# A change to a kernel

A Trainium2 kernel in Tile for eight cores. Each change is traced through the code before it is run; then its result is given, and at the end why.

## The inputs

From the reference program:

~~~python
kernel_name = 'mk_xattn_ffn_d1_seqx_r4_42dba7'
~~~

The reference program's inputs, by name, type and shape, before any split over the cores:

~~~text
x: bfloat16 [4, 512, 512]
ctx_2048: bfloat16 [4, 512, 512]
L0_xattn_q_w: bfloat16 [512, 2048]
L0_xattn_q_b: bfloat16 [2048]
L0_xattn_k_w: bfloat16 [512, 2048]
L0_xattn_k_b: bfloat16 [2048]
L0_xattn_v_w: bfloat16 [512, 2048]
L0_xattn_v_b: bfloat16 [2048]
L0_xattn_ki_w: bfloat16 [512, 2048]
L0_xattn_ki_b: bfloat16 [2048]
L0_xattn_vi_w: bfloat16 [512, 2048]
L0_xattn_vi_b: bfloat16 [2048]
L0_xattn_o_w: bfloat16 [2048, 512]
L0_xattn_o_b: bfloat16 [512]
L0_xattn_nq_s: bfloat16 [2048]
L0_xattn_nkt_s: bfloat16 [2048]
L0_xattn_nki_s: bfloat16 [2048]
L0_ffn_w1: bfloat16 [1408, 512]
L0_ffn_w2: bfloat16 [512, 1408]
L0_ffn_w3: bfloat16 [1408, 512]
~~~

## The kernel

This version passes the check below.

~~~python
import math
from contextlib import ExitStack
import concourse.bass as bass
import concourse.tile as tile
from concourse import mybir
from concourse.libnrt import (
    PhysicalAddress,
    get_dma_mask_from_physical,
    logical_to_physical_core_id,
)
BF = mybir.dt.bfloat16
F32 = mybir.dt.float32
ALU = mybir.AluOpType
ACT = mybir.ActivationFunctionType
AX = mybir.AxisListType
ET = mybir.EngineType
P = 128
NH = 8
MAGIC = 12582912.0
GROUP = [list(range(8))]
def input_shard_spec():
    pair = ("core_a", "core_b")
    every = ("core_a", "core_b", "hbm")
    spec = {
        "x": (pair, None, None),
        "ctx_2048": (pair, None, None),
        "L0_xattn_o_w": ("hbm", None),
        "L0_ffn_w1": (every, None),
        "L0_ffn_w3": (every, None),
        "L0_ffn_w2": (every, None),
    }
    for n in ("q", "k", "v", "ki", "vi"):
        spec[f"L0_xattn_{n}_w"] = (None, "hbm")
        spec[f"L0_xattn_{n}_b"] = ("hbm",)
    for n in ("nq_s", "nkt_s", "nki_s"):
        spec[f"L0_xattn_{n}"] = ("hbm",)
    return spec
def _target(arm, rank):
    base = arm.logical - arm.logical % 8
    phys = logical_to_physical_core_id(base + rank, arm.node_id_4)
    pa = PhysicalAddress.from_phys(phys, node_id=arm.node_id_4)
    return pa, get_dma_mask_from_physical(int(arm) % 128, phys)
def kernel(tc, ins, outs):
    nc = tc.nc
    with ExitStack() as es:
        _body(tc, nc, ins, outs[0], es)
def _body(tc, nc, ins, out, es):
    x = ins["x"]
    ctx = ins["ctx_2048"]
    W = {n: ins[f"L0_xattn_{n}_w"] for n in ("q", "k", "v", "ki", "vi", "o")}
    w1, w2, w3 = ins["L0_ffn_w1"], ins["L0_ffn_w2"], ins["L0_ffn_w3"]
    hh = nc.sync.partition_id() & 1
    cp = es.enter_context(tc.sbuf_pool(name="const", bufs=1))
    wp = es.enter_context(tc.sbuf_pool(name="work", bufs=2))
    absr = cp.tile([1, 8, 4], F32, name="absr")
    wall = cp.tile([P, 8, 2112], BF, name="wall")
    ssr = cp.tile([P, 8], F32, name="ssr")
    colr = cp.tile([P, 4], F32, name="colr")
    por = [cp.tile([P, 512], F32, name=f"por{i}") for i in range(2)]
    fin = [cp.tile([P, 7, 256], BF, name=f"fin{i}") for i in range(4)]
    es.enter_context(tc.manual_schedule(engines={ET.PE, ET.Activation, ET.DVE, ET.Pool}))
    ones = cp.tile([P, P], BF, name="ones")
    nc.vector.memset(ones[:], 1.0)
    zeros = cp.tile([P, 8], BF, name="zeros")
    nc.vector.memset(zeros[:], 0.0)
    ident = cp.tile([P, P], BF, name="ident")
    nc.gpsimd.memset(ident[:], 0.0)
    nc.gpsimd.affine_select(
        out=ident[:], in_=ident[:], compare_op=ALU.not_equal, fill=1.0,
        base=0, pattern=[[-1, P]], channel_multiplier=1)
    onesf = cp.tile([P, P], F32, name="onesf")
    nc.vector.memset(onesf[:], 1.0)
    epsb = cp.tile([P, 4], F32, name="epsb")
    nc.vector.memset(epsb[:, 0:1], 1e-5)
    nc.vector.memset(epsb[:, 1:2], 2048 * 1e-6)
    nc.vector.memset(epsb[:, 2:3], math.log(2048.0 / math.sqrt(128.0)))
    nc.vector.memset(epsb[:, 3:4], -MAGIC)
    mhalf = cp.tile([P, 1], F32, name="mhalf")
    nc.vector.memset(mhalf[:], -0.5)
    ind = cp.tile([P, 4, 2], BF, name="ind")
    nc.vector.memset(ind[:, 0:2, 0:1], 1.0)
    nc.vector.memset(ind[:, 0:2, 1:2], 0.0)
    nc.vector.memset(ind[:, 2:4, 0:1], 0.0)
    nc.vector.memset(ind[:, 2:4, 1:2], 1.0)
    nc.vector.memset(ind[0:1, 2, 0:1], 1.0)
    nc.vector.memset(ind[0:1, 2, 1:2], 0.0)
    for f in fin[:3]:
        nc.vector.memset(f[:], 0.0)
    nc.scalar.preload_act_table_set("natural_log_exp_and_others")
    vec = cp.tile([64, P], BF, name="vec")
    for i, n in ((2, "ki_b"), (5, "nq_s"), (7, "nki_s"), (1, "k_b"), (6, "nkt_s"),
                 (0, "q_b"), (3, "v_b"), (4, "vi_b")):
        (nc.scalar if i in (2, 5, 7, 1) else nc.gpsimd).dma_start(
            out=vec[8 * i:8 * i + 8, :],
            in_=ins[f"L0_xattn_{n}"].rearrange("(h p) -> h p", p=P))
    cx = cp.tile([P, 4, 512], BF, name="cx", tag="cx")
    for i in range(2):
        nc.sync.dma_start(
            out=cx[:, 2 * i:2 * i + 2, :],
            in_=ctx[0, i * 256:(i + 1) * 256].rearrange("(t p) d -> p t d", p=P))
    wt = {}
    def loadw(n, a, b):
        if n not in wt:
            wt[n] = cp.tile([P, 4, 1024], BF, name=f"w{n}", tag=f"w{n}")
        nc.sync.dma_start(out=wt[n][:, :, a:b], in_=W[n].rearrange("(c p) n -> p c n", p=P)[:, :, a:b])
    xs = cp.tile([P, 4, 512], BF, name="xs")
    for i, off in ((0, hh * 256), (1, 256 - hh * 256)):
        nc.sync.dma_start(
            out=xs[:].rearrange("p (t s) d -> p s t d", s=2)[:, i],
            in_=x[0, bass.ds(off, 256), :].rearrange("(t p) d -> p t d", p=P))
    for a, b in ((0, 256), (256, 512), (512, 1024)):
        loadw("ki", a, b)
        loadw("k", a, b)
    loadw("q", 0, 512)
    loadw("q", 512, 1024)
    n1 = cp.tile([P, 2, 512], BF, name="n1")
    n3 = cp.tile([P, 2, 512], BF, name="n3")
    n2 = cp.tile([64, 1408], BF, name="n2")
    nc.sync.dma_start(out=n1[:, 0, :], in_=w1[0:128, :])
    nc.sync.dma_start(out=n1[0:48, 1, :], in_=w1[128:176, :])
    nc.sync.dma_start(out=n3[:, 0, :], in_=w3[0:128, :])
    nc.sync.dma_start(out=n3[0:48, 1, :], in_=w3[128:176, :])
    nc.sync.dma_start(out=n2[:], in_=w2[:, :])
    for n in ("vi", "v"):
        loadw(n, 0, 512)
        loadw(n, 512, 1024)
    ow = cp.tile([P, NH, 512], BF, name="ow")
    nc.sync.dma_start(out=ow[:], in_=W["o"].rearrange("(h p) n -> p h n", p=P))
    ob = cp.tile([P, 512], BF, name="ob")
    nc.sync.dma_start(out=ob[:], in_=ins["L0_xattn_o_b"][:].partition_broadcast(P))
    kT = cp.tile([P, NH, 512], BF, name="kT", tag="kT")
    qT = cp.tile([P, NH, 512], BF, name="qT")
    aT = cp.tile([P, NH, 512], BF, name="aT")
    sso = cp.tile([P, 8], F32, name="sso")
    cT = cp.tile([P, 4, 512], BF, name="cT", tag="cT")
    xT = cp.tile([P, 4, 512], BF, name="xT", tag="xT")
    vA = cp.tile([P, 3, NH, 129], BF, name="vA")
    vM = cp.tile([P, NH, 258], BF, name="vM")
    mean = cp.tile([P, 4], F32, name="mean")
    mean127 = cp.tile([P, 4], F32, name="mean127")
    wr = cp.tile([P, 2112], BF, name="wr")
    wm = cp.tile([P, 2112], BF, name="wm")
    xb = cp.tile([P, 2, 512], F32, name="xb", tag="xn")
    nc.gpsimd.memset(fin[3][:], 0.0)
    nc.gpsimd.memset(vA[:, :, :, 128:129], 1.0)
    nc.gpsimd.memset(vM[:, :, 0:129], 0.0)
    nc.gpsimd.memset(vM[0:1, :, 128:129], 1.0)
    nc.gpsimd.memset(vM[:, :, 257:258], 1.0)
    nc.gpsimd.memset(vM[0:1, :, 257:258], 0.0)
    cc = es.enter_context(tc.collective(
        replica_groups=GROUP,
        shared_outs=[absr[:], wall[:], ssr[:], colr[:]] + [b[:] for b in por + fin],
        sems=10,
    ))
    s_abs, s_w, s_ss, s_col, s_p0, s_p1, *s_fin = cc.sems
    s_po = (s_p0, s_p1)
    def to_pair(buf_out, buf_in, sem):
        for arm in tc.SwitchCoreId([ET.Pool], n=128):
            pa, mask = _target(arm, (arm.logical % 8) ^ 1)
            cc.remote_dma(
                buf_out, buf_in, remote_sem=sem, pid=pa.pnc,
                routing_id=pa.rid, dma_engine_mask=mask,
            )
    def from_pair(buf_out, sem):
        cc.wait_inc(sem, 16, acquire=[buf_out])
    def to_rank0(i, buf_in):
        for arm in tc.SwitchCoreId([ET.Pool], n=128):
            me = arm.logical % 8
            if me:
                pa, mask = _target(arm, 0)
                cc.remote_dma(fin[i][:, me - 1, :], buf_in, remote_sem=s_fin[i], pid=pa.pnc,
                              routing_id=pa.rid, dma_engine_mask=mask)
            else:
                total = sum(
                    bin(get_dma_mask_from_physical(
                        logical_to_physical_core_id(arm.logical + r, arm.node_id_4),
                        int(arm) % 128)).count("1")
                    for r in range(1, 8))
                cc.wait_inc(s_fin[i], total, acquire=[fin[i][:]])
    def stats(src, dst):
        st = wp.tile([P, 6], F32, name="bst")
        nc.vector.bn_stats(st[:], src)
        nc.vector.bn_aggr(dst, st[:])
    with tc.psum_pool(name="ps1", bufs=1, reuse_waits="tile") as pp:
        def bank(name="mm"):
            return pp.tile([P, 512], F32, name=name, tag="mm", bufs=5)
        def tbank(shape, name):
            return pp.tile(shape, BF, name=name, tag="tp", bufs=2)
        def transpose_tokens(src, dst, t, pt, evac=None):
            for c in range(4):
                nc.tensor.transpose(pt[:, c, :], src[:, t, c * P:(c + 1) * P], ident[:])
            evac = evac or (nc.vector.tensor_copy if t % 2 else nc.scalar.copy)
            evac(dst[:, :, t * P:(t + 1) * P], pt[:])
        warm = pp.tile([P, P], F32, name="warm", tag="ss", bufs=1)
        def keep_warm(n):
            for i in range(n):
                nc.tensor.matmul(warm[:], ones[:], ones[:], start=True, stop=True)
        keep_warm(26)
        for t in range(4):
            transpose_tokens(cx, cT, t, pp.tile([P, 4, P], BF, name="ptc", tag="mm", bufs=5))
        keep_warm(14)
        pv = tbank([P, 64], "pv")
        nc.tensor.transpose(pv[:], vec[:], ident[0:64, 0:64])
        vecT = cp.tile([P, 8, 8], F32, name="vecT")
        nc.vector.tensor_copy(vecT[:].rearrange("p a b -> p (a b)"), pv[:])
        QB, KB, KIB = vecT[:, 0], vecT[:, 1], vecT[:, 2]
        vb = cp.tile([P, 8], F32, name="vb")
        sk = cp.tile([P, 3, 8], F32, name="sk")
        nc.vector.tensor_mul(sk[:, 0], vecT[:, 5], vecT[:, 7])
        nc.vector.tensor_mul(sk[:, 1], vecT[:, 5], vecT[:, 6])
        nc.vector.tensor_mul(sk[:, 2], sk[:, 1], vecT[:, 1])
        nc.vector.tensor_add(vb[:], vecT[:, 3], vecT[:, 4])
        xn = cp.tile([P, 4, 512], BF, name="xn", tag="xn")
        mv1 = cp.tile([P, 4, 2], F32, name="mv1")
        rs1 = cp.tile([P, 4], F32, name="rs1")
        sqs = {}
        pss = pp.tile([P, 8], F32, name="pss", tag="ss", bufs=1)
        nc.tensor.matmul(pss[:], ones[:], zeros[:], start=True, stop=False, skip_group_check=True)
        def proj_k(h):
            ps = bank()
            hs = slice(h * P, (h + 1) * P)
            for c in range(4):
                nc.tensor.matmul(ps[:, 0:257], wt["ki"][:, c, hs], cT[:, c, 0:257],
                                 start=c == 0, stop=c == 3)
            for c in range(4):
                nc.tensor.matmul(ps[:, 257:512], wt["k"][:, c, hs], cT[:, c, 257:512],
                                 start=c == 0, stop=c == 3)
            sq = wp.tile([P, 512], BF, name="sq", bufs=5)
            nc.scalar.activation(sq[:, 0:257], ps[:, 0:257], ACT.Square, bias=KIB[:, h:h + 1])
            nc.scalar.activation(sq[:, 257:512], ps[:, 257:512], ACT.Square, bias=KB[:, h:h + 1])
            if h < 5:
                nc.scalar.activation(kT[:, h, 257:512], ps[:, 257:512], ACT.Identity,
                                     bias=sk[:, 2, h:h + 1], scale=sk[:, 1, h:h + 1])
            if h == 0:
                for t in range(4):
                    stats(xs[:, t, :], mv1[:, t, :])
            nc.vector.tensor_scalar(kT[:, h, 0:257], ps[:, 0:257], KIB[:, h:h + 1],
                                    sk[:, 0, h:h + 1], ALU.add, ALU.mult)
            if h >= 5:
                nc.vector.tensor_scalar(kT[:, h, 257:512], ps[:, 257:512], KB[:, h:h + 1],
                                        sk[:, 1, h:h + 1], ALU.add, ALU.mult)
            sqs[h] = sq
        def proj_q(h):
            ps = bank()
            hs = slice(h * P, (h + 1) * P)
            for c in range(4):
                nc.tensor.matmul(ps[:], wt["q"][:, c, hs], xT[:, c, :], start=c == 0, stop=c == 3)
            sq = wp.tile([P, 512], BF, name="sq", bufs=5)
            nc.scalar.activation(sq[:], ps[:], ACT.Square, bias=QB[:, h:h + 1])
            nc.vector.tensor_scalar(qT[:, h, :], ps[:], QB[:, h:h + 1], None, ALU.add)
            sqs[h] = sq
        def sumsq(h, o):
            for t in range(4):
                nc.tensor.matmul(pss[:, o + t:o + t + 1], sqs[h][:, t * P:(t + 1) * P], ones[:, 0:1],
                                 start=False, stop=h == NH - 1, skip_group_check=True)
        cen = cp.tile([P, 4, 512], BF, name="cen", tag="cx")
        cmb = cp.tile([P, 4, 3], BF, name="cmb")
        def token_means():
            pm = bank("pm")
            for c in range(4):
                for t in range(4):
                    nc.tensor.matmul(pm[:, 2 * c:2 * c + 2], cx[:, t, c * P:(c + 1) * P], ind[:, t, :],
                                     start=t == 0, stop=t == 3)
            pmv = pm[:, 0:8].rearrange("p (c k) -> p c k", k=2)
            nc.vector.tensor_scalar(cmb[:, :, 0], pmv[:, :, 0], 1.0 / 257, None, ALU.mult)
            nc.vector.tensor_scalar(cmb[:, :, 2], pmv[:, :, 1], 1.0 / 255, None, ALU.mult)
        def centre(c):
            for j, (a, b) in enumerate(((0, 257), (257, 512))):
                nc.vector.tensor_scalar(cen[:, c, a:b], cT[:, c, a:b], cmb[:, c, 2 * j:2 * j + 1],
                                        None, ALU.subtract)
        def weight_transpose(k):
            if k < 2:
                src = (n1, n3)[k]
                pt = tbank([P, 4, 176], "ptw")
                for c in range(4):
                    nc.tensor.transpose(pt[:, c, 0:128], src[:, 0, c * P:(c + 1) * P], ident[:])
                    nc.tensor.transpose(pt[:, c, 128:176], src[0:48, 1, c * P:(c + 1) * P], ident[0:48, 0:48])
            else:
                pt = tbank([P, 11, 64], "ptw2")
                for j in range(11):
                    nc.tensor.transpose(pt[:, j, :], n2[:, j * P:(j + 1) * P], ident[0:64, 0:64])
            nc.scalar.activation(wm[:, k * 704:(k + 1) * 704], pt[:].rearrange("p c f -> p (c f)"),
                                 ACT.Abs, accum_out=ab[:, k:k + 1])
            nc.vector.tensor_copy(wr[:, k * 704:(k + 1) * 704], pt[:].rearrange("p c f -> p (c f)"))
        ab = cp.tile([P, 4], F32, name="ab")
        abo = cp.tile([1, 4], F32, name="abo")
        nc.vector.memset(ab[:], 0.0)
        LAG = 3
        for h in range(NH):
            proj_k(h)
            if h >= LAG:
                sumsq(h - LAG, 0)
            if h == 1:
                token_means()
            if h == 1:
                nc.scalar.activation(rs1[:], mv1[:, :, 1], ACT.Ln, bias=epsb[:, 0:1])
                nc.scalar.activation(rs1[:], rs1[:], ACT.Exp, scale=-0.5)
                for t, eng in ((0, nc.vector), (2, nc.gpsimd), (1, nc.vector), (3, nc.gpsimd)):
                    eng.tensor_scalar(
                        xn[:, t, :], xs[:, t, :], mv1[:, t, 0:1], rs1[:, t:t + 1], ALU.subtract, ALU.mult)
            if h >= 4:
                transpose_tokens(xn, xT, h - 4, tbank([P, 4, P], "pt"))
        thr = cp.tile([P, 4], F32, name="thr")
        nthr = cp.tile([P, 4], F32, name="nthr")
        def share_mean():
            pab = bank("pab")
            nc.tensor.matmul(pab[:, 0:4], onesf[:], ab[:], start=True, stop=True)
            nc.vector.tensor_copy(abo[:], pab[0:1, 0:4])
            inc = cc.remote_dma_broadcast_einops(absr[:], abo[:], remote_sem=s_abs, repeat="R p f -> S p R f")
            cc.wait_inc(s_abs, inc, acquire=[absr[:]])
        def thresholds():
            pam = bank("pam")
            nc.tensor.matmul(pam[:, 0:32], onesf[0:1, :], absr[:].rearrange("p r f -> p (r f)"),
                             start=True, stop=True)
            nc.vector.tensor_reduce(mean[:], pam[:, 0:32].rearrange("p (r f) -> p f r", f=4), AX.X, ALU.add)
            nc.vector.tensor_scalar(mean[:], mean[:], 1.0 / (1408 * 512), 1e-5, ALU.mult, ALU.max)
            nc.vector.tensor_scalar(thr[:], mean[:], 0.5 * (1 + 2.0 ** -20), None, ALU.mult)
            nc.vector.tensor_scalar(nthr[:], mean[:], -0.5 * (1 + 2.0 ** -20), None, ALU.mult)
            nc.vector.tensor_scalar(mean127[:], mean[:], 0.5 / 127.0, None, ALU.mult)
        def ternary(k):
            ks = slice(k * 704, (k + 1) * 704)
            nc.scalar.activation(wm[:, ks], wr[:, ks], ACT.Sign, bias=nthr[:, k:k + 1])
            nc.scalar.activation(wr[:, ks], wr[:, ks], ACT.Sign, bias=thr[:, k:k + 1])
            nc.gpsimd.tensor_tensor(wm[:, ks], wm[:, ks], wr[:, ks], ALU.add)
        for h in range(NH):
            proj_q(h)
            if h == 0:
                for k in range(NH - LAG, NH):
                    sumsq(k, 0)
            if h >= LAG:
                sumsq(h - LAG, 4)
            if h in (1, 2, 3):
                weight_transpose(h - 1)
            if h == 6:
                share_mean()
            if 1 <= h < 5:
                centre(h - 1)
            if h == 5:
                nc.vector.tensor_copy(cmb[:, :, 1:2], cen[:, :, 256:257])
                nc.vector.memset(cen[:, :, 256:257], 0.0)
        pc = bank("pc")
        def const_values(n, a, b):
            o = 0 if n == "vi" else 16
            w = b - a
            for h in range(NH):
                hs = slice(h * P, (h + 1) * P)
                for c in range(4):
                    nc.tensor.matmul(pc[:, o + w * h:o + w * h + w], wt[n][:, c, hs], cmb[:, c, a:b],
                                     start=c == 0, stop=c == 3)
        def proj_v(t):
            n = "vi" if t < 2 else "v"
            dst = (vA[:, 0, :, 0:128], vA[:, 1, :, 0:128], vM[:, :, 129:257], vA[:, 2, :, 0:128])[t]
            for hf in range(2):
                ps = bank()
                for c in range(4):
                    nc.tensor.matmul(ps[:], cen[:, c, t * P:(t + 1) * P],
                                     wt[n][:, c, hf * 512:(hf + 1) * 512], start=c == 0, stop=c == 3)
                src = ps[:].rearrange("p (b d) -> p b d", d=P)
                (nc.scalar.copy if hf else nc.vector.tensor_copy)(dst[:, hf * 4:hf * 4 + 4], src)
        sumsq(NH - 3, 4)
        sumsq(NH - 2, 4)
        const_values("vi", 0, 2)
        sumsq(NH - 1, 4)
        own_ss = cp.tile([P, 8], F32, name="own_ss")
        nc.vector.tensor_copy(sso[:, 0:4], pss[:, 0:4])
        nc.vector.tensor_copy(sso[:, 4:8:2], pss[:, 5:8:2])
        nc.vector.tensor_copy(sso[:, 5:8:2], pss[:, 4:8:2])
        to_pair(ssr[:], sso[:], s_ss)
        nc.vector.tensor_copy(own_ss[:], pss[:])
        from_pair(ssr[:], s_ss)
        pcv = pc[:, 0:16].rearrange("p (h k) -> p h k", k=2)
        cv = cp.tile([P, 8], F32, name="cv")
        v256 = cp.tile([P, 8], BF, name="v256")
        nc.vector.tensor_copy(v256[:], pcv[:, :, 1])
        proj_v(0)
        for i in range(2):
            p8 = bank("p8")
            for h in range(4):
                nc.tensor.matmul(p8[0:1, h * P:(h + 1) * P], v256[:, 4 * i + h:4 * i + h + 1], ident[:],
                                 start=True, stop=True)
            nc.scalar.copy(vM[0:1, 4 * i:4 * i + 4, 0:128],
                           p8[0:1, :].rearrange("p (h d) -> p h d", d=P))
        const_values("v", 2, 3)
        rt = cp.tile([P, 8], F32, name="rt")
        rb = cp.tile([P, 2, 512], BF, name="rb")
        dg = cp.tile([P, 8, P], BF, name="dg")
        nc.vector.tensor_add(rt[:], ssr[:], own_ss[:])
        nc.scalar.activation(rt[:], rt[:], ACT.Ln, bias=epsb[:, 1:2])
        nc.scalar.activation(rt[:], rt[:], ACT.Exp, scale=-0.5)
        for t in range(8):
            nc.vector.tensor_scalar(dg[:, t, :], ident[:], rt[:, t:t + 1], None, ALU.mult)
        proj_v(1)
        thresholds()
        for i in range(2):
            pb = bank("pb")
            for t in range(4):
                nc.tensor.matmul(pb[:, t * P:(t + 1) * P], ones[:], dg[:, 4 * i + t, :], start=True, stop=True)
            nc.scalar.copy(rb[:, i, :], pb[:])
        def scale_qk(eng, h):
            eng.tensor_tensor(kT[:, h, :], kT[:, h, :], rb[:, 0, :], ALU.mult)
            eng.tensor_tensor(qT[:, h, :], qT[:, h, :], rb[:, 1, :], ALU.mult)
        for h in range(6, NH):
            scale_qk(nc.gpsimd, h)
        scale_qk(nc.vector, 0)
        ternary(0)
        proj_v(2)
        scale_qk(nc.vector, 1)
        ternary(1)
        proj_v(3)
        ternary(2)
        scale_qk(nc.vector, 2)
        nc.vector.tensor_add(cv[:], vb[:], pcv[:, :, 0])
        nc.vector.tensor_add(cv[:], cv[:], pc[:, 16:24])
        chl = cp.tile([P, 8, 2], BF, name="chl")
        nc.vector.tensor_copy(chl[:, :, 0], cv[:])
        nc.vector.tensor_sub(chl[:, :, 1], cv[:], chl[:, :, 0])
        for h in range(3, 6):
            scale_qk(nc.vector, h)
    escale = 2048.0 / math.sqrt(128.0)
    rec = cp.tile([P, NH, 4, 2], F32, name="rec")
    x2 = cp.tile([P, 2, 512], F32, name="x2", tag="cx")
    poo = cp.tile([P, 2, 512], F32, name="poo", tag="wki")
    xcs = cp.tile([P, 2, 512], F32, name="xcs", tag="xT")
    xqs = cp.tile([P, 2, 2, 512], BF, name="xqs", tag="cT")
    am = cp.tile([P, 2], F32, name="am")
    st4 = cp.tile([P, 2, 4], F32, name="st4")
    sqj = cp.tile([P, 512], BF, name="sqj")
    mx = cp.tile([P, 2], F32, name="mx")
    qsc = cp.tile([P, 2], F32, name="qsc")
    sc = cp.tile([P, 2, 2], F32, name="sc")
    def flip(pt, u, evac=nc.scalar.copy):
        h, half = u % NH, u // NH
        for qc in range(2):
            nc.tensor.transpose(pt[:, qc, :], ohs[u][:, qc, :], ident[:])
        evac(aT[:, h, half * 256:half * 256 + 256], pt[:, 0:2].rearrange("p t q -> p (t q)"))
    def oproj(ps, s, heads=range(NH)):
        for h in heads:
            nc.tensor.matmul(ps, aT[:, h, s * P:(s + 1) * P], ow[:, h, :],
                             start=h == 0, stop=h == NH - 1)
    def send_partial(t, ps):
        nc.scalar.copy(poo[:, t, :], ps)
        to_pair(por[t][:], poo[:, t, :], s_po[t])
        from_pair(por[t][:], s_po[t])
    def chain0():
        xt, xc = x2[:, 0, :], xcs[:, 0, :]
        mv, rs = st4[:, 0, 0:2], st4[:, 0, 3:4]
        a, q = am[:, 0:1], qsc[:, 0:1]
        nc.gpsimd.tensor_tensor(xt, xt, por[0][:], ALU.add)
        yield
        stats(xt, mv)
        nc.gpsimd.tensor_scalar(rs, mv[:, 1:2], 1e-5, None, ALU.add)
        nc.gpsimd.tensor_tensor(rs, rs, mhalf[:], ALU.pow)
        yield
        nc.vector.tensor_scalar(xc, xt, mv[:, 0:1], None, ALU.subtract)
        nc.vector.tensor_reduce(mx[:, 0:1], xc, AX.X, ALU.max, apply_absolute_value=True)
        nc.vector.tensor_scalar(a, mx[:, 0:1], rs, 1e-5, ALU.mult, ALU.max)
        nc.vector.reciprocal(q, a)
        nc.vector.tensor_scalar(q, q, rs, 127.0, ALU.mult, ALU.mult)
        nc.vector.tensor_scalar(xc, xc, q, MAGIC, ALU.mult, ALU.add)
        nc.vector.tensor_scalar(xqs[:, 0, 0, :], xc, MAGIC, None, ALU.subtract)
        nc.vector.tensor_scalar(sc[:, 0, :], mean127[:, 0:2], a, None, ALU.mult)
        yield
    def chain(t):
        xt, xc = x2[:, t, :], xcs[:, t, :]
        sm, nm, ssx, rs = (st4[:, t, i:i + 1] for i in range(4))
        a, q = am[:, t:t + 1], qsc[:, t:t + 1]
        nc.vector.scalar_tensor_tensor(xt, xt, 0.0, por[t][:], ALU.add, ALU.add, accum_out=sm)
        yield
        nc.vector.tensor_scalar(nm, sm, -1.0 / 512, None, ALU.mult)
        nc.vector.tensor_scalar(xc, xt, nm, None, ALU.add)
        nc.scalar.activation(sqj[:], xt, ACT.Square, bias=nm, accum_out=ssx)
        nc.gpsimd.tensor_scalar(rs, ssx, 1.0 / 512, 1e-5, ALU.mult, ALU.add)
        nc.gpsimd.tensor_tensor(rs, rs, mhalf[:], ALU.pow)
        nc.vector.tensor_reduce(mx[:, t:t + 1], xc, AX.X, ALU.max, apply_absolute_value=True)
        yield
        nc.vector.tensor_scalar(a, mx[:, t:t + 1], rs, 1e-5, ALU.mult, ALU.max)
        nc.vector.reciprocal(q, a)
        nc.vector.tensor_scalar(q, q, rs, 127.0, ALU.mult, ALU.mult)
        nc.vector.tensor_scalar(xc, xc, q, MAGIC, ALU.mult, ALU.add)
        nc.vector.tensor_scalar(xqs[:, 0, t, :], xc, MAGIC, None, ALU.subtract)
        nc.vector.tensor_scalar(sc[:, t, :], mean127[:, 0:2], a, None, ALU.mult)
        yield
    PTs, ohs, late = {}, {}, []
    def finish_values():
        if late:
            o, v, r, a = late.pop()
            nc.vector.scalar_tensor_tensor(o, v, r, a, ALU.mult, ALU.add)
    NU = 2 * NH
    with tc.psum_pool(name="ps2", bufs=1, reuse_waits="tile") as pp:
        def scores(u):
            h, half = u % NH, u // NH
            PTs[u] = wp.tile([P, 4, 256], BF, name="PT", bufs=3)
            s2 = pp.tile([P, 4, 256], F32, name="s2", tag="s", bufs=2)
            for kc in range(4):
                nc.tensor.matmul(s2[:, kc, :], kT[:, h, kc * P:(kc + 1) * P],
                                 qT[:, h, half * 256:half * 256 + 256], start=True, stop=True)
            nc.scalar.activation(PTs[u][:], s2[:], ACT.Exp, scale=escale)
        def values(u, qc):
            h, half = u % NH, u // NH
            if qc == 0:
                ohs[u] = wp.tile([P, 2, P], BF, name="oh", bufs=4)
            PT = PTs[u]
            qs = slice(qc * P, (qc + 1) * P)
            av = pp.tile([P, 512], F32, name="av", tag="av", bufs=3)
            mm = lambda o, k, v, **kw: nc.tensor.matmul(o, PT[:, k, qs], v, skip_group_check=True, **kw)
            mm(av[:, 0:258], 2, vM[:, h, :], start=True, stop=False)
            mm(av[:, 0:129], 0, vA[:, 0, h, :], start=False, stop=False)
            mm(av[:, 0:129], 1, vA[:, 1, h, :], start=False, stop=False)
            mm(av[:, 129:258], 3, vA[:, 2, h, :], start=False, stop=True)
            avv = av[:, 0:258].rearrange("p (a b) -> p a b", a=2)
            r = rec[:, h, 2 * half + qc, :]
            nc.vector.reciprocal(r, avv[:, :, 128])
            finish_values()
            tmp = wp.tile([P, P], F32, name="tmp", bufs=3)
            nc.vector.tensor_scalar(tmp[:], avv[:, 0, 0:128], r[:, 0:1], None, ALU.mult)
            late.append((ohs[u][:, qc, :], avv[:, 1, 0:128], r[:, 1:2], tmp[:]))
        def small(name):
            return pp.tile([P, 512], F32, name=name, tag="av", bufs=3)
        col = cp.tile([P, 4], F32, name="col")
        hl = cp.tile([P, 2, 4], BF, name="hl")
        def const_col():
            pr = small("pr")
            for j in range(4):
                for h in range(NH):
                    nc.tensor.matmul(pr[:, 2 * j:2 * j + 2], ow[:, h, j * P:(j + 1) * P], chl[:, h, :],
                                     start=h == 0, stop=h == NH - 1)
            prs = cp.tile([P, 8], F32, name="prs")
            nc.vector.tensor_copy(prs[:], pr[:, 0:8])
            prv = prs[:].rearrange("p (j k) -> p j k", k=2)
            nc.vector.tensor_add(col[:], prv[:, :, 0], prv[:, :, 1])
            to_pair(colr[:], col[:], s_col)
            from_pair(colr[:], s_col)
            return cc.remote_dma_broadcast_einops(wall[:], wm[:], remote_sem=s_w, repeat="R p f -> S p R f")
        def const_row():
            pr2 = small("pr2")
            for j in range(4):
                for k in range(2):
                    nc.tensor.matmul(pr2[:, j * P:(j + 1) * P], hl[:, k, j:j + 1].to_broadcast([P, P]),
                                     ident[:], start=k == 0, stop=k == 1)
            crow = cp.tile([P, 512], F32, name="crow")
            nc.scalar.copy(crow[:], pr2[:])
            nc.gpsimd.tensor_tensor(crow[:], crow[:], ob[:], ALU.add)
            for t in range(2):
                nc.gpsimd.tensor_tensor(xb[:, t, :], xs[:, 2 * t, :], crow[:], ALU.add)
        def const_split():
            nc.vector.tensor_add(col[:], col[:], colr[:])
            nc.vector.tensor_copy(hl[:, 0, :], col[:])
            nc.vector.tensor_sub(hl[:, 1, :], col[:], hl[:, 0, :])
        scores(0)
        ch0 = chain0()
        for u in range(NU):
            if u + 1 < NU:
                scores(u + 1)
            if u + 2 == NU:
                nc.scalar.preload_act_table_set("silu_and_others")
            values(u, 0)
            if u > 1:
                pt = pp.tile([P, 2, P], BF, name="pt", tag="tp", bufs=1)
                flip(pt, u - 2, nc.vector.tensor_copy if u == NU - 1 else nc.scalar.copy)
            values(u, 1)
            if u == 1:
                inc_w = const_col()
            if u == 5:
                const_split()
            if u == 6:
                const_row()
                cc.wait_inc(s_w, inc_w, acquire=[wall[:]])
            if u == NH + 1:
                pA = small("pA")
                oproj(pA[:], 1)
                send_partial(0, pA[:])
            if u == NH + 2:
                pB = small("pB")
                oproj(pB[:], 0)
                nc.vector.tensor_add(x2[:, 0, :], xb[:, 0, :], pB[:])
            if u in (11, 14):
                next(ch0)
        finish_values()
    with tc.psum_pool(name="ps3", bufs=1, reuse_waits="tile") as pp:
        def bank(name="mm"):
            return pp.tile([P, 512], F32, name=name, tag="mm", bufs=6)
        def tbank(shape, name):
            return pp.tile(shape, BF, name=name, tag="tp", bufs=2)
        yos = cp.tile([P, 2, 512], BF, name="yos", tag="kT")
        xqTs = {}
        def transpose_in(t):
            pt = tbank([P, 4, P], "pt")
            for c in range(4):
                nc.tensor.transpose(pt[:, c, :], xqs[:, 0, t, c * P:(c + 1) * P], ident[:])
            xqT = xqs[:, 1, t, :].rearrange("p (c q) -> p c q", q=P)
            nc.scalar.copy(xqT, pt[:])
            xqTs[t] = xqT
        hus, hms, hqs, gs = {}, {}, {}, {}
        def up_mm(t, nb):
            rr = slice(2 * nb, 2 * nb + 2)
            g1, g3 = bank("g1"), bank("g3")
            for g, o in ((g1, 0), (g3, 704)):
                for c in range(4):
                    nc.tensor.matmul(g[:, 0:352], xqTs[t][:, c, :],
                                     wall[:, rr, o + c * 176:o + (c + 1) * 176],
                                     start=c == 0, stop=c == 3)
            if nb == 0:
                hus[t] = cp.tile([P, 1408], F32, name="hu", tag=("wv", "wk")[t])
                hms[t] = wp.tile([P, 4], F32, name="hm")
            gs[t, nb] = g1, g3
        def up_silu(t, nb):
            g1, g3 = gs[t, nb]
            sl = wp.tile([P, 352], F32, name="sl", bufs=3)
            nc.scalar.activation(sl[:], g1[:, 0:352], ACT.Silu, scale=sc[:, t, 0:1])
            gs[t, nb] = sl, g3
        def up_mul(t, nb):
            sl, g3 = gs[t, nb]
            nc.vector.tensor_mul(hus[t][:, nb * 352:(nb + 1) * 352], sl[:], g3[:, 0:352])
        def up_max(t, nb):
            hslice = hus[t][:, nb * 352:(nb + 1) * 352]
            nc.vector.tensor_reduce(hms[t][:, nb:nb + 1], hslice, AX.X, ALU.max, apply_absolute_value=True)
        cos = {}
        def chain_mid(t):
            hu = hus[t]
            ha = wp.tile([P, 1], F32, name="ha")
            hs = wp.tile([P, 1], F32, name="hs")
            co = wp.tile([P, 1], F32, name="co")
            nc.vector.tensor_reduce(ha[:], hms[t][:], AX.X, ALU.max)
            nc.vector.tensor_scalar(ha[:], ha[:], sc[:, t, 1:2], 1e-5, ALU.mult, ALU.max)
            nc.vector.reciprocal(hs[:], ha[:])
            nc.vector.tensor_scalar(hs[:], hs[:], sc[:, t, 1:2], 127.0, ALU.mult, ALU.mult)
            hq = cp.tile([P, 1408], BF, name="hq", tag=("wq", "wvi")[t])
            for i, (a, b) in enumerate(((0, 512), (512, 1024), (1024, 1408))):
                nc.vector.tensor_scalar(hu[:, a:b], hu[:, a:b], hs[:], MAGIC, ALU.mult, ALU.add)
                if t and i != 1:
                    nc.vector.tensor_scalar(hq[:, a:b], hu[:, a:b], MAGIC, None, ALU.subtract)
                elif t:
                    nc.scalar.activation(hq[:, a:b], hu[:, a:b], ACT.Identity, bias=epsb[:, 3:4])
            nc.vector.tensor_mul(co[:], ha[:], mean127[:, 2:3])
            cos[t] = co
            hqs[t] = hq
        def late_round(a, b):
            nc.scalar.activation(hqs[0][:, a:b], hus[0][:, a:b], ACT.Identity, bias=epsb[:, 3:4])
        hqTs = cp.tile([P, 2, 11, P], BF, name="hqTs")
        def transpose_mid(t):
            for a, b in ((0, 4), (4, 8), (8, 11)):
                pt = tbank([P, 4, P], "pth")
                for j in range(a, b):
                    nc.tensor.transpose(pt[:, j - a, :], hqs[t][:, j * P:(j + 1) * P], ident[:])
                nc.scalar.copy(hqTs[:, t, a:b, :], pt[:, 0:b - a, :])
        outv = out[:].flatten_outer_dims().rearrange("(r t p) d -> t p r d", t=2, p=P)
        def down(t, i, a, b):
            py = bank("py")
            for j in range(11):
                nc.tensor.matmul(
                    py[:, 0:b - a], hqTs[:, t, j, :],
                    wall[:, a // 64:b // 64, 1408 + j * 64:1408 + (j + 1) * 64],
                    start=j == 0, stop=j == 10)
            yo = yos[:, t, a:b]
            nc.vector.scalar_tensor_tensor(yo, py[:, 0:b - a], cos[t][:], x2[:, t, a:b], ALU.mult, ALU.add)
            to_rank0(i, yo)
            stores.append((t, i, a, b))
        stores = []
        flip(tbank([P, 4, P], "pt"), NU - 2, nc.vector.tensor_copy)
        pC = bank("pC")
        oproj(pC[:], 3, range(4))
        flip(tbank([P, 4, P], "pt"), NU - 1, nc.vector.tensor_copy)
        next(ch0)
        oproj(pC[:], 3, range(4, NH))
        send_partial(1, pC[:])
        pD = bank("pD")
        oproj(pD[:], 2)
        transpose_in(0)
        nc.vector.tensor_add(x2[:, 1, :], xb[:, 1, :], pD[:])
        ch1 = chain(1)
        next(ch1)
        up_mm(0, 0)
        up_silu(0, 0)
        next(ch1)
        up_mul(0, 0)
        up_mm(0, 1)
        up_silu(0, 1)
        next(ch1)
        up_mul(0, 1)
        up_max(0, 0)
        up_mm(0, 2)
        up_silu(0, 2)
        up_mul(0, 2)
        up_max(0, 1)
        transpose_in(1)
        up_mm(0, 3)
        up_silu(0, 3)
        up_mul(0, 3)
        up_max(0, 2)
        up_max(0, 3)
        chain_mid(0)
        for nb in range(4):
            up_mm(1, nb)
            up_silu(1, nb)
            if nb < 3:
                late_round((0, 512, 1024)[nb], (512, 1024, 1408)[nb])
            up_mul(1, nb)
            if nb:
                up_max(1, nb - 1)
        up_max(1, 3)
        transpose_mid(0)
        chain_mid(1)
        down(0, 0, 0, 256)
        down(0, 1, 256, 512)
        transpose_mid(1)
        down(1, 2, 0, 256)
        down(1, 3, 256, 512)
        for arm in tc.SwitchCoreId([ET.SP], n=128):
            if arm.logical % 8 == 0:
                for t, i, a, b in stores:
                    nc.sync.dma_start(out=outv[t, :, 0, a:b], in_=yos[:, t, a:b])
                    nc.sync.dma_start(out=outv[t, :, 1:8, a:b], in_=fin[i][:])
~~~

## The check

Each version is built for the chip and then run in the instruction-level simulator with its race detector on. The run must end, and the outputs must be finite and agree with the reference within bounds. A version can fail by a data race, a semaphore race, a deadlock, NaN or inf, wrong values, a read of memory that it has not written, or a refusal by the build. The simulator fills memory that was never written with NaN and refuses most reads of bytes that still belong to an earlier tile. Tile gives a tile its slot at its first write; tiles of one tag take their slots in the order in which the code first writes them, while other ready work may be reordered; a deadlock over slots is found when the kernel is built.

## Change 1, to the kernel above

~~~diff
--- before.py
+++ after.py
@@ -17,6 +17,7 @@
 P = 128
 NH = 8
 MAGIC = 12582912.0
+SAFE = 70.0
 GROUP = [list(range(8))]
 def input_shard_spec():
     pair = ("core_a", "core_b")
@@ -61,7 +62,7 @@
     es.enter_context(tc.manual_schedule(engines={ET.PE, ET.Activation, ET.DVE, ET.Pool}))
     ones = cp.tile([P, P], BF, name="ones")
     nc.vector.memset(ones[:], 1.0)
-    zeros = cp.tile([P, 8], BF, name="zeros")
+    zeros = cp.tile([P, 64], BF, name="zeros")
     nc.vector.memset(zeros[:], 0.0)
     ident = cp.tile([P, P], BF, name="ident")
     nc.gpsimd.memset(ident[:], 0.0)
@@ -205,17 +206,20 @@
         nc.vector.tensor_copy(vecT[:].rearrange("p a b -> p (a b)"), pv[:])
         QB, KB, KIB = vecT[:, 0], vecT[:, 1], vecT[:, 2]
         vb = cp.tile([P, 8], F32, name="vb")
+        bnd = cp.tile([P, 3], BF, name="bnd")
         sk = cp.tile([P, 3, 8], F32, name="sk")
         nc.vector.tensor_mul(sk[:, 0], vecT[:, 5], vecT[:, 7])
         nc.vector.tensor_mul(sk[:, 1], vecT[:, 5], vecT[:, 6])
         nc.vector.tensor_mul(sk[:, 2], sk[:, 1], vecT[:, 1])
         nc.vector.tensor_add(vb[:], vecT[:, 3], vecT[:, 4])
+        nc.vector.tensor_reduce(bnd[:, 0:1], sk[:, 0:2].rearrange("p a b -> p (a b)"), AX.X, ALU.max,
+                                apply_absolute_value=True)
         xn = cp.tile([P, 4, 512], BF, name="xn", tag="xn")
         mv1 = cp.tile([P, 4, 2], F32, name="mv1")
         rs1 = cp.tile([P, 4], F32, name="rs1")
         sqs = {}
-        pss = pp.tile([P, 8], F32, name="pss", tag="ss", bufs=1)
-        nc.tensor.matmul(pss[:], ones[:], zeros[:], start=True, stop=False, skip_group_check=True)
+        pss = pp.tile([P, 8, NH], F32, name="pss", tag="ss", bufs=1)
+        nc.tensor.matmul(pss[:].rearrange("p t h -> p (t h)"), ones[:], zeros[:], start=True, stop=False, skip_group_check=True)
         def proj_k(h):
             ps = bank()
             hs = slice(h * P, (h + 1) * P)
@@ -251,7 +255,7 @@
             sqs[h] = sq
         def sumsq(h, o):
             for t in range(4):
-                nc.tensor.matmul(pss[:, o + t:o + t + 1], sqs[h][:, t * P:(t + 1) * P], ones[:, 0:1],
+                nc.tensor.matmul(pss[:, o + t, h:h + 1], sqs[h][:, t * P:(t + 1) * P], ones[:, 0:1],
                                  start=False, stop=h == NH - 1, skip_group_check=True)
         cen = cp.tile([P, 4, 512], BF, name="cen", tag="cx")
         cmb = cp.tile([P, 4, 3], BF, name="cmb")
@@ -362,11 +366,13 @@
         const_values("vi", 0, 2)
         sumsq(NH - 1, 4)
         own_ss = cp.tile([P, 8], F32, name="own_ss")
-        nc.vector.tensor_copy(sso[:, 0:4], pss[:, 0:4])
-        nc.vector.tensor_copy(sso[:, 4:8:2], pss[:, 5:8:2])
-        nc.vector.tensor_copy(sso[:, 5:8:2], pss[:, 4:8:2])
+        hmax = cp.tile([P, 8], F32, name="hmax")
+        nc.vector.tensor_reduce(own_ss[:], pss[:], AX.X, ALU.add)
+        nc.vector.tensor_copy(sso[:, 0:4], own_ss[:, 0:4])
+        nc.vector.tensor_copy(sso[:, 4:8:2], own_ss[:, 5:8:2])
+        nc.vector.tensor_copy(sso[:, 5:8:2], own_ss[:, 4:8:2])
         to_pair(ssr[:], sso[:], s_ss)
-        nc.vector.tensor_copy(own_ss[:], pss[:])
+        nc.vector.tensor_reduce(hmax[:], pss[:], AX.X, ALU.max)
         from_pair(ssr[:], s_ss)
         pcv = pc[:, 0:16].rearrange("p (h k) -> p h k", k=2)
         cv = cp.tile([P, 8], F32, name="cv")
@@ -416,6 +422,9 @@
         nc.vector.tensor_sub(chl[:, :, 1], cv[:], chl[:, :, 0])
         for h in range(3, 6):
             scale_qk(nc.vector, h)
+        nc.vector.tensor_mul(hmax[:], hmax[:], rt[:])
+        nc.vector.tensor_mul(hmax[:], hmax[:], rt[:])
+        nc.vector.tensor_reduce(bnd[:, 1:3], hmax[:].rearrange("p (a b) -> p a b", a=2), AX.X, ALU.max)
     escale = 2048.0 / math.sqrt(128.0)
     rec = cp.tile([P, NH, 4, 2], F32, name="rec")
     x2 = cp.tile([P, 2, 512], F32, name="x2", tag="cx")
@@ -546,6 +555,54 @@
             nc.vector.tensor_add(col[:], col[:], colr[:])
             nc.vector.tensor_copy(hl[:, 0, :], col[:])
             nc.vector.tensor_sub(hl[:, 1, :], col[:], hl[:, 0, :])
+        bm = cp.tile([1, 4], F32, name="bm")
+        safe = cp.tile([1, 1], mybir.dt.int32, name="safe")
+        def bound_rows():
+            pb = small("pbnd")
+            for i in range(3):
+                nc.tensor.matmul(pb[0:1, i * P:(i + 1) * P], bnd[:, i:i + 1], ident[:], start=True, stop=True)
+            nc.vector.tensor_reduce(bm[:, 0:3], pb[0:1, 0:3 * P].rearrange("p (a b) -> p a b", a=3),
+                                    AX.X, ALU.max)
+            nc.vector.tensor_mul(bm[:, 3:4], bm[:, 0:1], bm[:, 0:1])
+            nc.vector.scalar_tensor_tensor(bm[:, 3:4], bm[:, 3:4], bm[:, 1:2], bm[:, 2:3], ALU.mult, ALU.mult)
+            nc.vector.tensor_scalar(safe[:], bm[:, 3:4], (SAFE / escale) ** 2, None, ALU.is_lt)
+        def guarded(half):
+            qm = cp.tile([P, 2], F32, name="qm")
+            qr = cp.tile([P, 2], F32, name="qr")
+            qp = cp.tile([P, 512], BF, name="qp")
+            qt = cp.tile([P, 4, P], BF, name="qt")
+            qo = cp.tile([P, P], F32, name="qo")
+            qb = cp.tile([P, P], BF, name="qb")
+            def head(h):
+                for qc in range(2):
+                    q0 = half * 256 + qc * P
+                    s1 = pp.tile([P, 512], F32, name="s1", tag="av", bufs=3)
+                    nc.tensor.matmul(s1[:], qT[:, h, q0:q0 + P], kT[:, h, :], start=True, stop=True)
+                    for i, (a, b) in enumerate(((0, 257), (257, 512))):
+                        nc.vector.tensor_reduce(qm[:, i:i + 1], s1[:, a:b], AX.X, ALU.max)
+                    nc.vector.tensor_scalar(qm[:], qm[:], -escale, None, ALU.mult)
+                    for i, (a, b) in enumerate(((0, 257), (257, 512))):
+                        nc.scalar.activation(qp[:, a:b], s1[:, a:b], ACT.Exp, scale=escale, bias=qm[:, i:i + 1])
+                    pt = pp.tile([P, 4, P], BF, name="ptg", tag="tp", bufs=1)
+                    for kc in range(4):
+                        nc.tensor.transpose(pt[:, kc, :], qp[:, kc * P:(kc + 1) * P], ident[:])
+                    nc.scalar.copy(qt[:], pt[:])
+                    av = pp.tile([P, 512], F32, name="avg", tag="av", bufs=3)
+                    mm = lambda o, k, v, **kw: nc.tensor.matmul(o, qt[:, k, :], v, skip_group_check=True, **kw)
+                    mm(av[:, 0:258], 2, vM[:, h, :], start=True, stop=False)
+                    mm(av[:, 0:129], 0, vA[:, 0, h, :], start=False, stop=False)
+                    mm(av[:, 0:129], 1, vA[:, 1, h, :], start=False, stop=False)
+                    mm(av[:, 129:258], 3, vA[:, 2, h, :], start=False, stop=True)
+                    avv = av[:, 0:258].rearrange("p (a b) -> p a b", a=2)
+                    nc.vector.reciprocal(qr[:], avv[:, :, 128])
+                    nc.vector.tensor_scalar(qo[:], avv[:, 0, 0:128], qr[:, 0:1], None, ALU.mult)
+                    nc.vector.scalar_tensor_tensor(qb[:], avv[:, 1, 0:128], qr[:, 1:2], qo[:], ALU.mult, ALU.add)
+                    pf = pp.tile([P, 4, P], BF, name="ptf", tag="tp", bufs=1)
+                    nc.tensor.transpose(pf[:, 0, :], qb[:], ident[:])
+                    nc.scalar.copy(aT[:, h, q0:q0 + P], pf[:, 0, :])
+            with tc.If(ok == 0):
+                with tc.For_i(0, NH, 1) as i:
+                    head(i)
         scores(0)
         ch0 = chain0()
         for u in range(NU):
@@ -558,6 +615,11 @@
                 pt = pp.tile([P, 2, P], BF, name="pt", tag="tp", bufs=1)
                 flip(pt, u - 2, nc.vector.tensor_copy if u == NU - 1 else nc.scalar.copy)
             values(u, 1)
+            if u == 2:
+                bound_rows()
+            if u == 5:
+                ok = nc.values_load(safe[:], min_val=0, max_val=1,
+                                    skip_runtime_bounds_check_because="the result of a comparison is 0 or 1")
             if u == 1:
                 inc_w = const_col()
             if u == 5:
@@ -566,6 +628,7 @@
                 const_row()
                 cc.wait_inc(s_w, inc_w, acquire=[wall[:]])
             if u == NH + 1:
+                guarded(0)
                 pA = small("pA")
                 oproj(pA[:], 1)
                 send_partial(0, pA[:])
@@ -576,6 +639,9 @@
             if u in (11, 14):
                 next(ch0)
         finish_values()
+        for u in (NU - 2, NU - 1):
+            flip(pp.tile([P, 4, P], BF, name="pt", tag="tp", bufs=1), u, nc.vector.tensor_copy)
+        guarded(1)
     with tc.psum_pool(name="ps3", bufs=1, reuse_waits="tile") as pp:
         def bank(name="mm"):
             return pp.tile([P, 512], F32, name=name, tag="mm", bufs=6)
@@ -656,10 +722,8 @@
             to_rank0(i, yo)
             stores.append((t, i, a, b))
         stores = []
-        flip(tbank([P, 4, P], "pt"), NU - 2, nc.vector.tensor_copy)
         pC = bank("pC")
         oproj(pC[:], 3, range(4))
-        flip(tbank([P, 4, P], "pt"), NU - 1, nc.vector.tensor_copy)
         next(ch0)
         oproj(pC[:], 3, range(4, NH))
         send_partial(1, pC[:])
~~~

### Trace

1. The diff, hunk by hunk.
 - `SAFE = 70.0`: a constant.
 - `zeros` grows from 8 to 64 columns (bf16).
 - `bnd` [P,3] bf16 is new. Column 0 is a DVE max over `sk[:, 0:2]`.
 - `pss` becomes [P,8,8] fp32, still tag "ss". The opening matmul covers 64 columns.
 - `sumsq` writes column (o+t, h).
 - `own_ss` becomes a DVE reduce, `sso` is copied from it, and `hmax` is a max reduce of `pss`.
 - The end of ps1 scales `hmax` by `rt` twice and fills `bnd[:, 1:3]`.
 - ps2 gains `bm`, `safe`, `bound_rows` (tag "av") and `guarded` (tags "av" and "tp", six cp tiles, an If around a For_i).
 - New calls: `bound_rows` at u=2, `values_load` at u=5, `guarded(0)` at u=9, then two flips and `guarded(1)` at the end of ps2. The two flips leave ps3.

2. `pss` accumulation. The opener has `start=True` over 64 columns of zeros: 64 × 4 = 256 bytes, one bank. It clears the bank's bits, writes zeros and sets the bits of all 64 columns. Does each `start=False` matmul then add to a defined value? First trip: `sumsq(0, 0)` at h=3 adds to columns 0, 8, 16, 24. Middle: `sumsq(0, 4)` adds to 32, 40, 48, 56. Last: `sumsq(7, 4)` adds to 39, 47, 55, 63. Each column gets exactly one add onto 0. The Trainium skill's PSUM page states that a set bit means accumulate, so every column is finite and equals one head's sum of squares. `zeros` is fully written by `nc.vector.memset(zeros[:], 0.0)`.

3. The exchange. `own_ss` reduces [P,8,8] over the last axis to [P,8], the same total as before up to rounding. The old `sso[:, 4:8:2]` took `pss[:, 5:8:2]`; it now takes `own_ss[:, 5:8:2]`, the same swap. `to_pair` follows the three copies as before. Does anything read `own_ss` before its write? `nc.vector.tensor_add(rt[:], ssr[:], own_ss[:])` comes later and uses own order. `hmax` reads `pss` before ps1 closes, so the bank is not yet reused.

4. The bound. `bnd[:, 0:1]` is written after `sk[:, 0]` and `sk[:, 1]`. `hmax` times `rt` squared uses `rt` after Ln and Exp, in the same token order. `hmax` viewed as [P,2,4] reduces to [P,2], columns 1 and 2. All three columns are written in ps1. Is a bf16 output of a max reduce legal? The destination is SBUF, so PSUM's 4-byte write rule is not involved, and a max accumulates no rounding. What the builder's low-precision check does with max is not printed.

5. `bound_rows` at u=2. Three matmuls put `bnd` transposed into row 0, columns 0-383, of one bank. Each `start=True` clears bits but not data, and nothing accumulates across the three, so the repeated clears are harmless. The reduce of [1,3,128] writes `bm[:, 0:3]`; column 3 is written by the next multiply before it is read. `safe` is an int32 comparison result. DVE reads PSUM through a single tensor input. Legal.

6. Slots of "av" at u=2, 3 bufs. After `values(2,1)`, `late` still holds av(2,1). av(2,0) was finished inside `values(2,1)`. `pbnd` takes the third slot, and av(3,0) takes that of av(2,0) before `finish_values` consumes av(2,1). This has the shape of `pr2` at u=6. No cycle.

7. `ok`. The assignment at u=5 precedes `guarded(0)` at u=9, and it is one local of `_body` seen through the closure. `safe` was written at u=2; Tile orders the load on that write. The other names, `escale`, `small`, `pp`, `aT`, are bound by then. Inside `head` the inner `for i` is local to `head`, so it does not disturb the loop's `i`.

8. Slots inside `guarded(0)`. Live on entry: av(9,1), whose reader in `late` is traced only in `values(10,0)`, after the If. The body needs s1, avg, s1, avg. Could the second s1 wait for av(9,1)? With strict rotation it would, and that reader is later on DVE, giving a cycle. But slots come from a free pool: the first s1 ends with the two Exp activations, before avg is first written, so its slot is free again. At most one body tile is live beside av(9,1). The same holds over the loop's next heads. `finish_values()` precedes `guarded(1)`, so nothing is pending there.

9. "tp" with one buffer: `ptg` ends at `nc.scalar.copy(qt[:], pt[:])`, before `ptf` is written. Bytes: 4 × 128 × 2 = 1 KiB. Banks: s 2 × 4 KiB = 4, av 3, tp 1, total 8. Fits.

10. Values on either branch. At u=9, flip(7) has written the last head of half 0 in `aT`, so `guarded(0)` overwrites finished columns before `oproj(pA[:], 1)`. The two moved flips precede `guarded(1)`; ohs[14] and ohs[15] are complete after `finish_values()`, and "oh" has 4 buffers. `oproj(pC[:], 3, ...)` reads afterwards. With the branch skipped, `aT` is as before. With it taken, both blocks share one factor in numerator and denominator, since each uses its own row maximum, so the result agrees.

11. ACT tables. Exp in `guarded(1)` follows `preload_act_table_set("silu_and_others")`. The skill's ScalarE page says the back end puts a load before each activation that needs one, so a missing set is normally prevented.

12. Barriers. The For_i back edge resets semaphores behind an all-engine barrier. All engines of a core take the same branch from one `safe`. The wait on `s_w` ended at u=6, and no collective call sits in the loop, so differing `ok` on two cores cannot hang a peer.

13. Space, bytes per partition. The shared tiles wall, por, fin, absr, ssr and colr come to 52400. Constants, vec and cx give 57940. Five weights make 98900; xs, n1, n3, n2 make 109908; ow and ob 119124. kT, qT, aT, sso, cT, xT reach 151924; vA and vM 162244; mean, wr, wm and xn 174820. Small tiles, rb and dg reach about 179580; rec through crow 183044; hqTs 188676. The work pool adds 19176: 207852. New: qp 1024, qt 1024, qo 512, qb 256 and about 74 more: near 210742. Rounding small tiles to 32 bytes adds roughly 700, near 211450. The usable space is about 212,800 bytes, so about 1.3 KiB is left. Both `guarded` calls reuse the same tags.

14. Weighing. No certain fault appears. The riskiest new access is the second `s1` while av(9,1) is unread, closed by the first `s1` ending at the Exp activations before `avg`. Residual risk is the tight SBUF sum and the builder's handling of dynamic indices, the slots and the If. A pass is forecast.

Verdict before the run: it passes the check (chance of passing: 64 in 100).

### Result

The version deadlocked.

~~~text
concourse.bass_interp.DeadlockException: Deadlock detected!
Tile s1_1520 (needed by I-1507, BassTileConditionalBlock from kernel.py::603) is waiting for a slot of tag 'av' of pool 'ps2' (bufs=3); only 1 of that tag's slots is held (by av_1492), but this control-flow block can't start until as many are free as its body uses.
If the tiles on a line above must be live at the same time, raise bufs= for their tag or give some of them another tag.
Core 0, ins I-1569, InstMatmult from kernel.py::447 deadlocked waiting for instruction I-1543, InstTensorCopy from kernel.py::602 to complete in instruction I-1569
Core 0, ins I-1569, InstMatmult from kernel.py::447 deadlocked waiting for instruction I-1567, InstTensorCopy from kernel.py::602 to complete in instruction I-1569
Core 0, ins I-1569, InstMatmult from kernel.py::447 deadlocked waiting for instruction I-1507, BassTileConditionalBlock from kernel.py::603 to start in instruction I-1569
Core 0, ins I-1569, InstMatmult from kernel.py::447 deadlocked waiting for instruction I-1558, InstMatmult from kernel.py::591 to start in instruction I-1569
Core 0, ins I-1570, InstMatmult from kernel.py::447 deadlocked waiting for instruction I-1569, InstMatmult from kernel.py::447 to start in instruction I-1570
Core 0, ins I-1570, InstMatmult from kernel.py::447 deadlocked waiting for instruction I-1558, InstMatmult from kernel.py::591 to start in instruction I-1570
Core 0, ins I-1571, InstMatmult from kernel.py::447 deadlocked waiting for instructio
~~~

## Trying a fix

The message says the conditional block I-1507 (line 603, `with tc.If(ok == 0):`) needs slots of tag 'av' (bufs=3), and one is held by av_1492. `head` writes `s1`, `avg`, `s1`, `avg`, four tiles of that tag, so the block likely asks for all three slots before it starts. At u=9 `values(9, 1)` leaves its `av` in `late`; the only reader left is traced by `finish_values()` in `values(10, 0)`, after the block. The slot waits for that reader, and the reader stands behind the block. The `oproj` matmuls at line 447 only wait behind it; the message is cut there. The added `guarded(0)` set it off. A repair can read the pending tile before the block; a fourth buffer has no bank. `guarded(1)` already follows `finish_values()`.

~~~diff
--- before.py
+++ after.py
@@ -629,4 +629,5 @@
                 cc.wait_inc(s_w, inc_w, acquire=[wall[:]])
             if u == NH + 1:
+                finish_values()
                 guarded(0)
                 pA = small("pA")
~~~

With `late` emptied first, no `av` tile is unread when either block starts, so all three slots can be free; the single "tp" tile also ends at its copy. The call in `values(10, 0)` then finds an empty list. Space and banks do not change: eight banks, about 1.3 KiB of SBUF left. What the deadlock may have hidden remains: dynamic indices in `head` and the loop inside the If. A pass is more likely than not. Chance of passing: 64 in 100.

The patched version passed the check.

The pass confirms that reading av(9,1) before the block removes the deadlock, and that the kernel fits in SBUF and the dynamic indices build. It does not show whether the guarded arm ran, and the patched version was not run on a chip. The patch cures the fault. It gives up one deferral: the last combine of `values(9, 1)` no longer comes after the reciprocal of `values(10, 0)`. No other place needs mending.

## Why change 1 failed

The rule comes from the message: for a tag like "av", whose tiles in the body are all first written there, a control-flow block starts only when as many slots are free together as its body uses. With one of the 3 "av" slots held, 2 free slots were refused, and the patched version passes with all 3 free, so the body's count is 3. Before the change the only control-flow blocks printed in this loop were the `tc.SwitchCoreId` arms of `to_pair`, whose bodies write no "av" tile, so the deferred read in `late` always came through, and straight-line tiles such as `pA` took a free slot one at a time.

On a chip. The build stops while the instructions are being ordered, so no program exists and nothing reaches a chip.

The trace in hindsight. Step 8 went wrong. It found the right place, av(9,1) unread with its reader in `values(10, 0)`, and then closed it with "the first `s1` ends with the two Exp activations, before avg is first written, so its slot is free again". That assumed the If body takes slots one by one, as straight-line code does. How few tiles are live inside the body does not help, because the body is scheduled as one unit.

The printed code showed the imbalance: `bufs=3` for "av", four "av" tiles written per trip of `head`, and `late` non-empty at the call. The four tiles alone are no fault, since the patched version passes with 3 buffers. The contrast was also visible: `finish_values()` stands before `guarded(1)` and not before `guarded(0)`, a difference that step 8 noted without using.

Step 14 repeated the same wrong closure. Step 12 is also false where it says that the wait on `s_w` ended at u=6: `cc.wait_inc` there only declares the count and holds no engine. The deadlock does not turn on this.

To carry over. When a conditional block is added in Tile, compare the slots of each tag that can be free at its entry with what its whole body uses. A tile whose last reader is issued after the block keeps its slot until then, so it may stay unread only where enough other slots of its tag are free.
